# A change to a kernel

A Trainium2 kernel in raw Bass. Each change is traced through the code before it is run; then its result is given, and at the end why.

## The inputs

The reference program's inputs, by name, type and shape:

~~~text
L0_attn_x: float32 [8, 256, 128]
L0_attn_norm_w: float32 [128]
L0_attn_in_proj_w: float32 [772, 128]
L0_attn_conv_w: float32 [256, 4]
L0_attn_conv_b: float32 [256]
L0_attn_A_log: float32 [4]
L0_attn_D: float32 [4]
L0_attn_dt_bias: float32 [4]
L0_attn_out_proj_w: float32 [128, 256]
L0_ffn_norm_gamma: float32 [128]
L0_ffn_slot_norm_gamma: float32 [128]
L0_ffn_slot_embeds: float32 [8, 64, 128]
L0_ffn_w1: float32 [8, 128, 512]
L0_ffn_b1: float32 [8, 512]
L0_ffn_w2: float32 [8, 512, 128]
L0_ffn_b2: float32 [8, 128]
L0_c: float32 [8, 128]
L0_wmod: float32 [128, 768]
~~~

## The kernel

This version passes the check below. Parts that the changes do not touch are left out, as marked.

~~~python
import concourse.bass as bass
from concourse import mybir
from contextlib import ExitStack
def kernel_body(
    nc: bass.Bass,
    x: bass.AP,
    norm_w: bass.AP,
    in_proj_w: bass.AP,
    conv_w: bass.AP,
    conv_b: bass.AP,
    A_log: bass.AP,
    D: bass.AP,
# ... lines 13 to 24 left out
):
# ... lines 26 to 28 left out
    AX = mybir.AxisListType
    B, L, DM = x.shape
    H = A_log.shape[0]
    DI = out_proj_w.shape[1]
    HD = DI // H
    TAPS = conv_w.shape[1]
    E, S, _ = slot_embeds.shape
    HID = w1.shape[2]
    P = 128
    CT = DI // P
    NT = L // P
    SL = E * S
    MT = SL // P
    HC = HID // P
    BP = 2
    TP = BP * NT
    W = BP * L
# ... lines 46 to 54 left out
    with ctx:
# ... lines 56 to 58 left out
        def sem(name, count=1):
            per_pass[name] = count
            return name, [ctx.enter_context(nc.semaphore(f"{name}_{j}")) for j in range(2)]
        def wait(eng, s, j, it, k=None):
            name, sems = s
            n = per_pass[name]
            eng.wait_ge(sems[j], it * n + (n if k is None else k))
# ... lines 66 to 73 left out
        neg_half = sb("neg_half", [P, TP])
# ... lines 75 to 83 left out
        spare = as_loaded[:, (ROW_BLOCKS + 7 + MT + CT) * P:(ROW_BLOCKS + 7 + MT + 2 * CT + 2 * BP * CT) * P]
        spare = spare.rearrange("p (n k d) -> p n k d", k=CT, d=P)
        diag_d = spare[:, 0, :, :]
        wo_gated = [spare[:, 1 + BP * j:1 + BP * (j + 1), :, :] for j in range(2)]
        dt_nat = sb("dt_nat", [H, P])
# ... lines 89 to 95 left out
        blk = sb("blk", [P, 2, H])
        dtb_row = sb("dtb_row", [P, H])
        expA_row = sb("expA_row", [P, H])
        expA_t = sb("expA_t", [P, H])
        RB1, RB2 = 0, E * HC
# ... lines 101 to 103 left out
        VR = RSG + 1
        vec_nat = sb("vec_nat", [VR, P])
        vecT = sb("vecT", [P, VR])
# ... lines 107 to 113 left out
        slotsT = sb("slotsT", [P, E, B, S])
# ... lines 115 to 118 left out
        xin = two("xin", [P, TP, P])
        bst = two("bst", [P, TP, 6])
        mv = two("mv", [P, TP, 2])
        root = two("root", [P, TP])
        ms = two("ms", [P, TP])
        hh = two("hh", [P, TP, P])
        basis = two("basis", [P, TP, P])
        mods_bc = two("mods_bc", [P, BP, 5, P])
        xntok = two("xntok", [P, TP, P])
# ... lines 128 to 133 left out
        dv = two("dv", [P, 8, TP * H])
        Q = two("Q", [P, TP, P], bf16)
        ksm = two("ksm", [P, W], bf16)
        rsm = two("rsm", [P, H, W], bf16)
        gm = two("gm", [P, BP, 3, P])
        seg_e = two("seg_e", [P, 3, 512])
        seg_m = two("seg_m", [P, 3, 512])
        xn2tok = two("xn2tok", [P, TP, P + 1])
        rshift = two("rshift", [P, NT], bf16)
        cshift = two("cshift", [P, MT], bf16)
        rcs = two("rcs", [P, MT])
        lt_sb = [t[:, 0:NT, :] for t in seg_e]
        e_disp = [t[:, 0:NT, :] for t in seg_m]
        dtx = [t[:, :, :].rearrange("p k t -> p (k t)").rearrange("p (t c) -> p t c", t=TP) for t in xcT]
        xn2T = CTr
        slots = [t[:, :].rearrange("p (m d) -> p m d", m=MT) for t in BT]
        bank = [ctx.enter_context(nc.psum_tensor(f"bank{i}", [P, 512], fp32)) for i in range(8)]
        s_c, s_vec, s_wmod, s_wmod_b, s_w, s_dt, s_wo, s_se, s_small = [
            ctx.enter_context(nc.semaphore(n))
            for n in ("s_c", "s_vec", "s_wmod", "s_wmod_b", "s_w", "s_dt", "s_wo", "s_se", "s_small")]
        s_pool = ctx.enter_context(nc.semaphore("s_pool"))
        s_pe0 = ctx.enter_context(nc.semaphore("s_pe0"))
        s_dve0 = ctx.enter_context(nc.semaphore("s_dve0"))
        s_act0 = ctx.enter_context(nc.semaphore("s_act0"))
        s_ready = ctx.enter_context(nc.semaphore("s_ready"))
        s_mod = ctx.enter_context(nc.semaphore("s_mod"))
        s_eo_ones = ctx.enter_context(nc.semaphore("s_eo_ones"))
        x_in = sem("x_in", 16)
# ... lines 162 to 168 stand in the diff
        xnT_ps = sem("xnT_ps")
        xnT_done = sem("xnT_done")
        pool_own = sem("pool_own", 17)
        proj_ps = sem("proj_ps", 5)
        z_ps = sem("z_ps", 2)
        nabs_done = sem("nabs_done")
        edt_done = sem("edt_done")
        rec_done = sem("rec_done")
        xbc_done = sem("xbc_done", 4)
        conv_done = sem("conv_done", 2)
        silu_done = sem("silu_done", 4)
        w_done = sem("w_done")
        cum_ps = sem("cum_ps")
        parts_done = sem("parts_done")
        parts_ps = sem("parts_ps")
        ksm_done = sem("ksm_done")
        rsm_in = sem("rsm_in", 16)
        g_ps = sem("g_ps", 2)
        g_done = sem("g_done", 2)
        xht_ps = sem("xht_ps", 2)
        dtx_done = sem("dtx_done", 2)
        seg_ps = sem("seg_ps", 6)
        seg_done = sem("seg_done", 6)
        m_done = sem("m_done", 6)
        y_ps = sem("y_ps", 2)
        yg_done = sem("yg_done", 2)
# ... lines 195 to 201 stand in the diff
        xn2T_ps = sem("xn2T_ps", 2)
        xn2T_done = sem("xn2T_done", 2)
        lt_ps = sem("lt_ps", 4)
        lt_done = sem("lt_done", 4)
        rshift_done = sem("rshift_done", 2)
        ls_ps = sem("ls_ps", 4)
        cshift_done = sem("cshift_done", 2)
        shift_ps = sem("shift_ps", 8)
        disp_done = sem("disp_done", 4)
        comb_done = sem("comb_done", 4)
        slots_ps = sem("slots_ps", 4)
        slots_done = sem("slots_done", 2)
# ... lines 214 to 219 left out
        w2_sb = two("w2_sb", [P, HC, P])
        act_h = [zsT[0], zsT[1]], [xcT[0], xcT[1]]
        gate_bc = seg_e[0][:, 0:2, :].rearrange("p a (b d) -> p (a b) d", d=P)
        b2_bc = seg_e[0][:, 2, :].rearrange("p (m d) -> p m d", d=P)
        AHEAD, AHEAD_B = 2, B // 2
        w1_ahead = [t[:, :, :].rearrange("p t d -> p (t d)") for t in xntok]
        pre = [t[:, :, :].rearrange("p t d -> p (t d)") for t in xin], [t[:, :] for t in xnT]
        w1_ahead_in = sem("w1_ahead_in", 16)
        pre_ps = sem("pre_ps", HC // 2)
        pre_done = sem("pre_done", HC // 2)
        w1_in = sem("w1_in", 16)
        w2_in = sem("w2_in", 16)
        hid_ps = sem("hid_ps", HC)
        gelu_done = sem("gelu_done", HC)
# ... lines 234 to 243 left out
        PASSES = B // (2 * BP)
        EARLY = B - BP
        VV, NABS, EDT, U, U2, PP, DTH, WD = range(8)
        U4 = NABS
        POOL_VAR1, POOL_MS1, POOL_DT, POOL_BASIS, POOL_VAR, POOL_MS = 1, 2, 2, 13, 14, 16
        N_VEC, N_SMALL = 16 * 6, 16 * (3 + H)
# ... lines 250 to 272 left out
        def tile_cols(t, n=P):
            return slice(t * n, t * n + n)
        block = ctx.enter_context(nc.Block())
        @block.sync
        def _(sp):
            x_v = x.rearrange("b (n p) d -> p (b n) d", p=P)
            out_v = out.rearrange("b (n p) d -> p (b n) d", p=P)
            def load_x(j, it):
                sp.dma_start(xin[j][:, :, :], x_v[:, bass.ds(it * 2 * TP + j * TP, TP), :]).then_inc(x_in[1][j], 16)
# ... lines 282 to 288 left out
            sp.dma_start(dtb_row[:, :],
                         dt_bias.rearrange("(o h) -> o h", o=1).broadcast_to((P, H))).then_inc(s_small, 16)
            sp.dma_start(expA_row[:, :],
                         A_log.rearrange("(o h) -> o h", o=1).broadcast_to((P, H))).then_inc(s_small, 16)
            for h in range(H):
                sp.dma_start(d_col[(h % 2) * HD:(h % 2 + 1) * HD, h // 2:h // 2 + 1],
                             D[h:h + 1].rearrange("(o h) -> o h", o=1).broadcast_to((HD, 1))).then_inc(s_small, 16)
            sp.dma_start(se_nat[:, :, :],
                         slot_embeds.rearrange("(n a) s d -> (a s) n d", a=P // S)).then_inc(s_se, 16)
            sp.dma_start(wo_nat[:, :], out_proj_w).then_inc(s_wo, 16)
            def load_mods(j, it):
                m0 = 2 if it == 0 else 0
                for bi in range(BP):
                    sp.dma_start(mods_bc[j][:, bi, m0:5, :].rearrange("p m d -> p (m d)"),
                                 mod_dram[bass.ds(it * 2 * BP + (j * BP + bi), 1), m0 * P:5 * P].broadcast_to((P, (5 - m0) * P))
# ... lines 304 to 314 left out
            def next_mods(j, it):
                if it == 0:
                    return
                wait_before(sp, h2_done, j, it)
                load_mods(j, it)
            def send_parts(j, it):
# ... lines 321 to 324 left out
                sp.dma_start(rsm[j][0:3, :, :], ksm[j][PART_ROW:PART_ROW + 3 * H, :]).then_inc(rsm_in[1][j], 16)
# ... lines 326 to 329 left out
            def load_w2(j, it):
                sp.dma_start(w2_sb[j][:, :, :],
                             w2[bass.ds(it * 2 + j, 1), :, :].rearrange("o (c p) d -> p (o c) d", p=P)
                             ).then_inc(w2_in[1][j], 16)
            for j in range(2):
                wait(sp, xnT_ps, j, PASSES - 1)
                sp.dma_start(w1_ahead[j], w1[AHEAD + j:AHEAD + j + 1, :, :].rearrange("o d h -> d (o h)")
# ... lines 337 to 344 left out
            for e in range(2):
                sp.dma_start(b2_bc[e * S:(e + 1) * S, :, :],
                             b2.rearrange("(o m e) d -> o e m d", o=1, e=2)[:, e, :, :].broadcast_to((S, MT, P))
                             ).then_inc(s_rows_bc, 16)
            for it in range(E // 2 - 1):
                for j in range(2):
                    wait(sp, hid_ps, j, it)
# ... lines 352 to 364 left out
        def _(pool):
# ... lines 366 to 373 left out
            for j in range(2):
                nc.gpsimd.memset(Q[j][:, :, 0:3], -1.0).then_inc(s_pool, 1)
                nc.gpsimd.memset(Q[j][:, :, 3:P], 0.0).then_inc(s_pool, 1)
                nc.gpsimd.memset(xn2tok[j][:, :, P:P + 1], 1.0).then_inc(s_pool, 1)
            pool.wait_ge(s_pool, 11)
            nc.gpsimd.tensor_copy(ident_b[:, :], ident[:, :]).then_inc(s_pool, 1)
            nc.gpsimd.tensor_single_scalar(neg_ident[:, :], ident[:, :], -1.0, ALU.mult).then_inc(s_pool, 1)
            nc.gpsimd.affine_select(out=future[:, :], in_=future[:, :], compare_op=ALU.is_ge, fill=-1e30, base=0,
                                    pattern=[[1, P]], channel_multiplier=-1).then_inc(s_pool, 1)
            nc.gpsimd.tensor_tensor(blk[:, 0, :], ident[:, PART_ROW:PART_ROW + H],
                                    ident[:, PART_ROW + H:PART_ROW + 2 * H], ALU.add).then_inc(s_pool, 1)
            pool.wait_ge(s_pool, 15)
            nc.gpsimd.tensor_tensor(blk[:, 1, :], blk[:, 0, :],
                                    ident[:, PART_ROW + 2 * H:PART_ROW + 3 * H], ALU.add).then_inc(s_pool, 1)
# ... lines 388 to 392 left out
            def inverse_root(kind, done, at, ready, src, k, tiles):
                def visit(j, it):
                    wait(pool, done, j, it, k)
                    nc.gpsimd.tensor_scalar(root[j][:, tiles], src(j)[:, tiles],
                                            (LN_EPS, RMS_EPS, NORM_FLOOR ** 2 / DM)[kind], None,
                                            ALU.max if kind == 2 else ALU.add).then_inc(pool_own[1][j], 1)
                    wait(pool, pool_own, j, it, at)
                    nc.gpsimd.tensor_tensor(root[j][:, tiles], root[j][:, tiles], neg_half[:, tiles], ALU.pow
                                            ).then_inc(ready[1][j], 1)
# ... lines 402 to 404 left out
            def ms_root(bi):
                return inverse_root(2, ms2_done, POOL_MS + bi, ms_root_done, mean_squares, bi + 1, of_batch(bi))
            def add_basis(j, it):
                wait(pool, h_done, j, it)
                wait(pool, mods_in, j, it)
                for bi in range(BP):
                    t = slice(bi * NT, (bi + 1) * NT)
                    q = nc.gpsimd.tensor_tensor(basis[j][:, t, :], hh[j][:, t, :],
                                                mods_bc[j][:, bi, 2, :].unsqueeze(1).broadcast_to((P, NT, P)), ALU.mult)
                q.then_inc(pool_own[1][j], 1)
                wait(pool, pool_own, j, it, POOL_BASIS)
                nc.gpsimd.tensor_tensor(basis[j][:, :, :], basis[j][:, :, :], xin[j][:, :, :], ALU.add
# ... lines 417 to 419 left out
            def gate_weights(j, it):
# ... lines 421 to 423 left out
                for bi in range(BP):
                    q = nc.gpsimd.tensor_tensor(wo_gated[j][:, bi, :, :], woT[:, :, :],
                                                mods_bc[j][:, bi, 2, :].unsqueeze(1).broadcast_to((P, CT, P)), ALU.mult)
                q.then_inc(basis_done[1][j], 1)
            def softplus(j, it):
                d = dv[j]
# ... lines 430 to 432 left out
                nc.gpsimd.tensor_tensor(d[:, U, :], d[:, U, :], d[:, EDT, :], ALU.mult).then_inc(pool_own[1][j], 1)
                wait(pool, pool_own, j, it, POOL_DT + 2)
                nc.gpsimd.tensor_tensor(d[:, U2, :], d[:, U, :], d[:, U, :], ALU.mult).then_inc(pool_own[1][j], 1)
                wait(pool, pool_own, j, it, POOL_DT + 3)
                nc.gpsimd.tensor_tensor(d[:, U4, :], d[:, U2, :], d[:, U2, :], ALU.mult)
                for k, to in ((0, DTH), (2, EDT), (4, PP)):
                    q = nc.gpsimd.tensor_scalar(d[:, to, :], d[:, U2, :], 2.0 * ATANH[k + 1], 2.0 * ATANH[k],
                                                ALU.mult, ALU.add)
                q.then_inc(pool_own[1][j], 1)
                wait(pool, pool_own, j, it, POOL_DT + 4)
                nc.gpsimd.tensor_tensor(d[:, PP, :], d[:, PP, :], d[:, U4, :], ALU.mult).then_inc(pool_own[1][j], 1)
                wait(pool, pool_own, j, it, POOL_DT + 5)
                nc.gpsimd.tensor_tensor(d[:, PP, :], d[:, PP, :], d[:, EDT, :], ALU.add).then_inc(pool_own[1][j], 1)
                wait(pool, pool_own, j, it, POOL_DT + 6)
                nc.gpsimd.tensor_tensor(d[:, PP, :], d[:, PP, :], d[:, U4, :], ALU.mult).then_inc(pool_own[1][j], 1)
                wait(pool, pool_own, j, it, POOL_DT + 7)
                nc.gpsimd.tensor_tensor(d[:, PP, :], d[:, PP, :], d[:, DTH, :], ALU.add).then_inc(pool_own[1][j], 1)
                wait(pool, pool_own, j, it, POOL_DT + 8)
                nc.gpsimd.tensor_tensor(d[:, PP, :], d[:, PP, :], d[:, U, :], ALU.mult).then_inc(pool_own[1][j], 1)
                wait(pool, pool_own, j, it, POOL_DT + 9)
                nc.gpsimd.tensor_tensor(d[:, DTH, :], d[:, PP, :], d[:, VV, :], ALU.add).then_inc(pool_own[1][j], 1)
# ... lines 454 to 456 left out
                nc.gpsimd.tensor_tensor(d[:, WD, :].rearrange("p (t h) -> p t h", h=H),
                                        d[:, DTH, :].rearrange("p (t h) -> p t h", h=H),
                                        expA_t[:, :].unsqueeze(1).broadcast_to((P, TP, H)), ALU.mult
                                        ).then_inc(w_done[1][j], 1)
            var_root1 = inverse_root(0, var_done, POOL_VAR1, root_done, variances, 1, slice(0, TP))
            ms_root1 = inverse_root(1, ms_done, POOL_MS1, root_done, mean_squares, 1, slice(0, TP))
# ... lines 463 to 470 left out
        def _(pe):
# ... lines 472 to 480 left out
            def first_mods(j):
                o = bank[5 + j][:, :].rearrange("p (b m d) -> p b m d", b=BP, m=2)
                for bi in range(BP):
                    b = j * BP + bi
                    nc.tensor.matmul(o[:, bi, :, :].rearrange("p m d -> p (m d)"), cs[:, b:b + 1].broadcast_to((P, P)),
                                     wmod_sb[:, 0:2 * P], start=bi == 0, stop=False, skip_group_check=True)
                nc.tensor.matmul(o[:, :, 1, :], one.broadcast_to((P, P)), one.unsqueeze(1).broadcast_to((P, BP, P)),
# ... lines 488 to 490 left out
            for n in range(ROW_BLOCKS):
                q = nc.tensor.transpose(bank[1 + n // 4][:, tile_cols(n % 4)], w_nat[:, n, :], ident[:, :])
            pe.wait_ge(s_dt, 16)
            nc.tensor.transpose(bank[2][:, 2 * P:2 * P + H], dt_nat[:, :], ident[0:H, 0:H]).then_inc(s_pe0, 1)
# ... lines 495 to 503 left out
            def t_wo():
                pe.wait_ge(s_dve0, DVE_ROWS)
                pe.wait_ge(s_wo, 16)
                for k in range(CT):
                    q = nc.tensor.transpose(bank[7][:, tile_cols(k)], wo_nat[:, tile_cols(k)], ident[:, :])
                q.then_inc(s_pe0, 1)
            def t_slot_embeds():
                pe.wait_ge(s_act0, ACT_SE_UNIT)
                for m in range(MT):
                    q = nc.tensor.transpose(bank[4][:, tile_cols(m)], se_nat[:, m, :], ident[:, :])
                q.then_inc(s_pe0, 1)
            pe.wait_ge(s_pool, POOL_ALL)
            def t_xn(j, it):
# ... lines 517 to 520 left out
                for t in range(TP):
                    q = nc.tensor.transpose(bank[4 * j + 3][:, tile_cols(t)], xntok[j][:, t, 0:P], ident[:, :])
                q.then_inc(xnT_ps[1][j], 1)
            def t_xn2(bi):
                def visit(j, it):
                    wait(pe, xn2_done, j, it, bi + 1)
                    for n in range(NT):
                        q = nc.tensor.transpose(bank[4 * j + bi][:, L + n * P:L + (n + 1) * P],
                                                xn2tok[j][:, bi * NT + n, 0:P], ident[:, :])
                    q.then_inc(xn2T_ps[1][j], 1)
                return visit
            def project1(j, it):
# ... lines 533 to 536 left out
                for t in range(TP):
                    q = mm(b3[:, t * H:(t + 1) * H], xnT[j][:, tile_cols(t)], winT[:, DT0:ROWS])
# ... lines 539 to 552 left out
            def scores(j, it):
                wait(pe, xbc_done, j, it)
                for bi in range(BP):
# ... lines 556 to 560 left out
            def running_sums(j, it):
# ... lines 562 to 564 left out
                mm(o[:, 0:TP * H], causal[:, :], dv[j][:, WD, :], stop=False)
                w4 = dv[j][:, WD, :].rearrange("p (b n h) -> p b n h", b=BP, n=NT)
                o4 = o[:, 0:TP * H].rearrange("p (b n h) -> p b n h", b=BP, n=NT)
                mm(o4[:, :, 1, :], ones_sq[:, :], w4[:, :, 0, :], start=False).then_inc(cum_ps[1][j], 1)
            def part_rows(j, it):
                wait(pe, parts_done, j, it)
                o = bank[4 * j + 2][:, :].bitcast(bf16)
                for t in range(TP):
                    q = nc.tensor.transpose(o[:, tile_cols(t)], Q[j][:, t, :], ident_b[:, :])
                q.then_inc(parts_ps[1][j], 1)
            def t_xh(j, it):
                for bi in range(BP):
                    wait(pe, g_done, j, it, bi + 1)
                    wait(pe, silu_done, j, it, 4)
                    for n in range(NT):
                        for k in range(CT):
                            t = bi * NT + n
                            q = nc.tensor.transpose(bank[4 * j + bi][:, tile_cols(n * CT + k)],
                                                    xhT[j][:, k, tile_cols(t)], ident[:, :])
                    q.then_inc(xht_ps[1][j], 1)
            def segment(f):
                def visit(j, it):
# ... lines 587 to 600 left out
                    else:
                        mm(o[:, :], ksm[j][:, bi * L + P:bi * L + L],
                           rsm[j][:, :, bi * L + P:(bi + 1) * L], stop=False)
                        mm(o[:, :].rearrange("p (h t) -> p h t", h=H), ident_b[:, :],
                           future[:, :].unsqueeze(1).broadcast_to((P, H, P)), start=False).then_inc(seg_ps[1][j], 1)
                return visit
            def y_of(bi):
                def visit(j, it):
# ... lines 609 to 616 left out
                    for g in range(NT):
                        for h in range(H):
# ... lines 619 to 621 left out
                            else:
                                o, s = o[:, P:L], seg_m[j][:, 2, tile_cols(h)]
# ... lines 624 to 627 left out
            def project_out(bi):
                def visit(j, it):
                    wait(pe, yg_done, j, it, bi + 1)
                    wait(pe, basis_done, j, it)
                    for n in range(NT):
                        t = bi * NT + n
                        for k in range(CT):
                            q = mm(bank[4 * j + bi][:, tile_cols(n)], xhT[j][:, k, tile_cols(t)], wo_gated[j][:, bi, k, :],
# ... lines 636 to 642 left out
            def logits(bi):
                def visit(j, it):
# ... lines 645 to 647 left out
                    else:
                        wait(pe, seg_done, j, it)
                        if it == PASSES - 1:
                            wait(pe, pre_done, j, 0)
                    for n in range(NT):
                        mm(by_token(j, bi, n)[:, :], xn2T[j][:, tile_cols(bi * NT + n)],
                           snT[:, :]).then_inc(lt_ps[1][j], 1)
                return visit
            def t_logits(bi):
                def visit(j, it):
# ... lines 658 to 661 left out
                    wait(pe, lt_done, j, it, 2 * bi + 2)
                    for m in range(MT):
                        o = by_slot(j, bi, m // 2)
                        for n in range(NT):
                            at = (m % 2) * L + n * P
                            q = nc.tensor.matmul(o[:, at:at + P], lt_sb[j][:, n, tile_cols(m)], ident[:, :],
                                                 is_transpose=True, start=at == 0, stop=at == 512 - P,
# ... lines 669 to 672 left out
            def shifts(bi):
                def visit(j, it):
                    wait(pe, rshift_done, j, it, bi + 1)
                    wait(pe, cshift_done, j, it, bi + 1)
                    for n in range(NT):
                        for m in range(MT):
                            q = nc.tensor.matmul(by_token(j, bi, n)[:, tile_cols(m)],
# ... lines 680 to 682 left out
                    for m2 in range(2):
                        for n in range(NT):
                            q = nc.tensor.matmul(by_slot(j, bi, m2)[:, :].rearrange("p (m t) -> p m t", m=2)[:, :, tile_cols(n)],
                                                 rshift[j][:, n:n + 1].broadcast_to((P, P)),
# ... lines 687 to 690 left out
            def fill_slots(bi):
                def visit(j, it):
                    wait(pe, disp_done, j, it, 2 * bi + 2)
                    for m in range(MT):
                        o = by_token(j, bi, m // 2)[:, (m % 2) * (P + 1):(m % 2 + 1) * (P + 1)]
                        for n in range(NT):
                            q = mm(o, e_disp[j][:, n, tile_cols(m)], xn2tok[j][:, bi * NT + n, :],
# ... lines 698 to 701 left out
            def t_slots(bi):
                def visit(j, it):
                    wait(pe, slots_done, j, it, bi + 1)
                    wait(pe, comb_done, j, it, 2 * bi + 2)
                    for m in range(MT):
                        q = nc.tensor.transpose(bank[4 * j + 2][:, tile_cols(m)], slots[j][:, m, :], ident[:, :])
# ... lines 708 to 722 left out
            def ahead_hidden(j):
                def visit():
# ... lines 725 to 728 left out
                    for k in range(HC):
                        q = mm(bank[4 * j + 2 + k // 2][:, tile_cols(k % 2, AHEAD_B * S)], w1_ahead[j][:, tile_cols(k)],
                               slotsT[:, AHEAD + j, 0:AHEAD_B, :].rearrange("p b s -> p (b s)"))
# ... lines 732 to 734 left out
            def early_hidden():
# ... lines 736 to 738 left out
                for k in range(HC):
                    nc.tensor.matmul(bank[k][:, 0:EARLY * S], w1_sb[0][:, tile_cols(k)],
# ... lines 741 to 746 left out
            def hidden(it):
                for j in range(2):
                    wait(pe, w1_in, j, it)
                    e = it * 2 + j
                    b0 = EARLY if e == 0 else AHEAD_B if e in (AHEAD, AHEAD + 1) else 0
                    for k in range(HC):
                        if j == 0:
                            wait_before(pe, gelu_done, 1, it)
                        else:
                            wait(pe, gelu_done, 0, it, k + 1)
                        nc.tensor.matmul(bank[k][:, b0 * S:], w1_sb[j][:, tile_cols(k)],
                                         slotsT[:, it * 2 + j, b0:, :].rearrange("p b s -> p (b s)"),
                                         start=e > 0, stop=True, skip_group_check=True).then_inc(hid_ps[1][j], 1)
            def outputs(it):
                if it >= 2:
# ... lines 762 to 777 stand in the diff
            for it in range(E // 2):
                hidden(it)
                outputs(it)
            def combine(b):
                j, it = b % 2, b // 2
                for n in range(NT):
                    for m in range(MT):
                        q = mm(bank[2 * j + n][:, 0:P + 1], combT[:, b, m, tile_cols(n)], eo[:, b, m, :],
                               start=m == 0, stop=m == MT - 1)
                    q.then_inc(comb_out_ps[1][j], 1)
            pe.wait_ge(s_eo_ones, 1)
            for b in range(B):
                if b % 4 == 0:
# ... lines 791 to 794 left out
        def _(act):
            A = nc.scalar.activation
# ... lines 797 to 799 left out
            A(cs_t[:, :], cT[:, :], ACT.Tanh, scale=0.5).then_inc(s_act0, 1)
            act.dma_start(dt_nat[:, :], in_proj_w[DT0:ROWS, :]).then_inc(s_dt, 16)
            vecs = [
                (RB1, E * HC, b1.rearrange("e (c p) -> (e c) p", p=P)),
# ... lines 804 to 811 left out
            def rsm_rows(j):
                act.wait_ge(s_pool, POOL_ALL)
                return A(rsm[j][:, :, :], blk[:, 1, :].unsqueeze(2).broadcast_to((P, H, W)), ACT.Copy)
            rsm_rows(0)
            def slot_squares():
                act.wait_ge(s_se, 16)
                for m in range(MT):
                    A(se_sq[:, :], se_nat[:, m, :], ACT.Square, scale=float(DM) ** -0.5,
                      accum_out=se_ss[:, m:m + 1]).then_inc(s_act0, 1)
                    act.wait_ge(s_act0, ACT_SE - MT + m + 1)
            def scale_win():
                act.wait_ge(s_dve0, DVE_VEC)
                act.wait_ge(s_pe0, PE_W)
                w = vecT[:, RNW:RNW + 1]
                A(winT[:, 0:512], bank[1][:, :], ACT.Identity, scale=w).then_inc(s_act0, 1)
                A(winT[:, 512:ROWS], bank[2][:, 0:ROWS - 512], ACT.Identity, scale=w).then_inc(s_act0, 1)
            def unit_slots():
                act.wait_ge(s_pool, POOL_SE)
                for m in range(MT):
                    q = A(se_nat[:, m, :], se_nat[:, m, :], ACT.Identity, scale=se_r[:, m:m + 1])
                q.then_inc(s_act0, 1)
            def copy_wo():
                act.wait_ge(s_pe0, PE_WO)
                A(woT[:, :, :], bank[7][:, 0:CT * P].rearrange("p (k d) -> p k d", k=CT), ACT.Copy).then_inc(s_act0, 1)
            def copy_sn():
                act.wait_ge(s_dve0, DVE_G)
                act.wait_ge(s_pe0, PE_SE)
                A(snT[:, :], bank[4][:, :], ACT.Identity, scale=g_all[:, :]).then_inc(s_act0, 1)
            def small_rows():
                act.wait_ge(s_small, N_SMALL)
                A(expA_t[:, :], expA_row[:, :], ACT.Exp)
                for k in range(CT):
                    q = A(diag_d[:, k, :], ident[:, :], ACT.Identity, scale=d_col[:, k:k + 1])
# ... lines 845 to 862 stand in the diff
                A(xnT[j][:, :], bank[4 * j + 3][:, :], ACT.Copy).then_inc(xnT_done[1][j], 1)
            def copy_xn2T(bi):
                def visit(j, it):
                    wait(act, xn2T_ps, j, it, bi + 1)
                    A(xn2T[j][:, bi * L:(bi + 1) * L], bank[4 * j + bi][:, L:2 * L], ACT.Copy
                      ).then_inc(xn2T_done[1][j], 1)
                return visit
            def first_tap(j, it):
                for k in range(CT):
                    wait(act, proj_ps, j, it, k + 2)
                    A(xcT[j][:, k, :], bank[4 * j + k][:, :], ACT.Identity, bias=vecT[:, RCB + k:RCB + k + 1],
                      scale=convw[:, k, TAPS - 1:TAPS]).then_inc(xbc_done[1][j], 1)
                wait(act, proj_ps, j, it, 4)
                A(BT[j][:, :], bank[4 * j + 2][:, :], ACT.Copy).then_inc(xbc_done[1][j], 1)
            def exp_dt(j, it):
                wait(act, nabs_done, j, it)
                A(dv[j][:, EDT, :], dv[j][:, NABS, :], ACT.Exp).then_inc(edt_done[1][j], 1)
            def copy_c(j, it):
                wait(act, proj_ps, j, it, 5)
                A(CTr[j][:, :], bank[4 * j + 3][:, :], ACT.Copy).then_inc(xbc_done[1][j], 1)
            def silu_z(k):
                def visit(j, it):
                    wait(act, z_ps, j, it, k + 1)
                    A(zsT[j][:, k, :], bank[4 * j + 2 + k][:, :], ACT.Silu).then_inc(silu_done[1][j], 1)
                return visit
            def silu_x(k):
                def visit(j, it):
                    wait(act, conv_done, j, it, k + 1)
                    A(xhT[j][:, k, :], xcT[j][:, k, :], ACT.Silu).then_inc(silu_done[1][j], 1)
                return visit
            def copy_scores(j, it):
                for bi in range(BP):
                    wait(act, g_ps, j, it, bi + 1)
                    A(gm[j][:, bi, :, :].rearrange("p n t -> p (n t)"), bank[4 * j + bi][:, 0:3 * P], ACT.Copy
                      ).then_inc(g_done[1][j], 1)
            def copy_parts(j, it):
                wait(act, parts_ps, j, it)
                A(ksm[j][:, :], bank[4 * j + 2][:, :].bitcast(bf16)[:, 0:W], ACT.Copy).then_inc(ksm_done[1][j], 1)
            def decay(f):
                def visit(j, it):
# ... lines 903 to 905 left out
                    A(seg_e[j][:, f % 3, :], bank[4 * j + 2 + f % 2][:, :], ACT.Exp).then_inc(seg_done[1][j], 1)
                return visit
            def copy_logits(bi):
                def visit(j, it):
                    for n in range(NT):
                        wait(act, lt_ps, j, it, 2 * bi + n + 1)
                        A(lt_sb[j][:, n, :], bank[4 * j + (2, 0)[bi] + n][:, :], ACT.Copy).then_inc(lt_done[1][j], 1)
                return visit
            def exps(bi):
                def visit(j, it):
                    for n in range(NT):
                        wait(act, shift_ps, j, it, 4 * bi + n + 1)
                        A(e_disp[j][:, n, :], bank[4 * j + (2, 0)[bi] + n][:, :], ACT.Exp).then_inc(disp_done[1][j], 1)
                    for m2 in range(2):
                        wait(act, shift_ps, j, it, 4 * bi + NT + m2 + 1)
                        A(combT[:, mods(j, it, bi), 2 * m2:2 * m2 + 2, :].rearrange("p b m t -> p (b m t)"),
                          bank[4 * j + (0, 2)[bi] + m2][:, :], ACT.Exp).then_inc(comb_done[1][j], 1)
                return visit
            def copy_slotsT(bi):
                def visit(j, it):
                    wait(act, slotsT_ps, j, it, bi + 1)
                    A(slotsT[:, :, mods(j, it, bi), :].rearrange("p e b s -> p e (b s)"),
                      bank[4 * j + 2][:, :].rearrange("p (e s) -> p e s", e=E),
                      ACT.Identity, scale=vecT[:, RG:RG + 1]).then_inc(slotsT_done[1][j], 1)
                return visit
            def copy_ahead(j):
                def visit():
                    for n in range(HC // 2):
# ... lines 934 to 936 left out
                        A(pre[j][n], bank[4 * j + 2 + n][:, :], ACT.Copy).then_inc(pre_done[1][j], 1)
                return visit
            visits = [((0, 6, 53, 56), mean_squares1), ((3, 12, 61, 65), copy_xnT), ((7, 14, 63, 68), exp_dt),
                      ((8, 15, 64, 69), first_tap), ((9, 17, 66, 73), copy_c), ((16, 22, 70, 76), silu_z(0)),
                      ((18, 24, 71, 78), silu_z(1)), ((19, 25, 72, 79), silu_x(0)), ((20, 26, 74, 80), silu_x(1)),
                      ((21, 29, 75, 83), copy_scores), ((23, 31, 77, 85), copy_parts), ((27, 33, 81, 87), decay(0)),
                      ((28, 34, 82, 88), decay(1)), ((30, 35, 84, 89), decay(2)), ((32, 38, 86, 92), decay(3)),
                      ((36, 39, 90, 93), decay(4)), ((37, 40, 91, 94), decay(5)),
                      ((41, 42, 95, 98), mean_squares2(0)), ((43, 47, 96, 101), mean_squares2(1)),
                      ((44, 48, 97, 102), copy_xn2T(0)), ((45, 49, 99, 103), copy_logits(0)),
                      ((46, 50, 100, 104), copy_xn2T(1)), ((51, 52, 105, 106), exps(0)),
                      ((54, 57, 107, 109), copy_logits(1)), ((55, 58, 108, 110), copy_slotsT(0)),
                      ((59, 60, 111, 112), exps(1)), ((62, 67, 113, 114), copy_slotsT(1))]
# ... lines 950 to 970 stand in the diff
            n0 = [0]
            def step0(q):
                n0[0] += 1
                q.then_inc(s_dve0, 1)
                dve.wait_ge(s_dve0, n0[0])
            dve.wait_ge(s_pe0, PE_C)
            step0(V.tensor_copy(cT[:, :], bank[0][:, P:P + B]))
            assert n0[0] == DVE_C
            dve.wait_ge(s_act0, ACT_TANH)
            step0(V.scalar_tensor_tensor(cs[:, :], cs_t[:, :], 1.0, cT[:, :], ALU.add, ALU.mult))
            step0(V.tensor_scalar(cs[:, :], cs[:, :], 0.5, None, ALU.mult))
            assert n0[0] == DVE_CS
# ... lines 983 to 988 left out
            def x1_tile(j, it, t, n=1):
                return x1tok[:, bass.ds(it * 2 * TP + (j * TP + t), n), :]
            def layer_input(layer, j, it, t):
                if layer == 0:
                    return xin[j][:, t, :]
                return x1_tile(j, it, t).rearrange("p t d -> p (t d)")
            def statistics_of(j, it, layer, tiles, own, done_signal):
                for t in tiles:
                    q = V.bn_stats(bst[j][:, t, :], layer_input(layer, j, it, t))
                step(j, it, q, own)
                for t in tiles:
                    q = V.bn_aggr(mv[j][:, t, :], bst[j][:, t, :])
                q.then_inc(done_signal[1][j], 1)
            def statistics1(j, it):
                wait(dve, x_in, j, it)
                statistics_of(j, it, 0, range(TP), own_norm1, var_done)
# ... lines 1005 to 1011 left out
            def vectors():
                dve.wait_ge(s_pe0, PE_VEC)
                step0(V.tensor_copy(vecT[:, :], bank[0][:, 0:VR]))
                assert n0[0] == DVE_VEC
                step0(V.tensor_tensor(g_all[:, :], vecT[:, RG:RG + 1], vecT[:, RSG:RSG + 1], ALU.mult))
                assert n0[0] == DVE_G
            def gate_of(g, sg):
                step0(V.tensor_scalar(sg, g, 0.0, 2.0, ALU.is_ge, ALU.mult))
                V.tensor_scalar(sg, sg, 1.0, None, ALU.subtract)
                step0(V.scalar_tensor_tensor(g, g, -1.0, g, ALU.mult, ALU.max))
                step0(V.tensor_scalar(g, g, 0.25, None, ALU.max))
                step0(V.tensor_tensor(g, g, sg, ALU.mult))
            def rows_of_mods():
                dve.wait_ge(s_pe0, PE_ROWS)
                for g, o in ((0, bank[7]), (1, bank[4])):
                    q = V.tensor_copy(mod_rows[:, 3 * g:3 * g + 3, :], o[0:B, 0:3 * P].rearrange("b (m d) -> b m d", m=3))
                step0(q)
                assert n0[0] == DVE_ROWS
                gate_of(mod_rows[:, 2:6:3, :], sgn_r[:, :, :])
                assert n0[0] == DVE_GATED
            def small_vectors():
                dve.wait_ge(s_small, N_SMALL)
                dve.wait_ge(s_pool, POOL_ALL)
            def mod_of(j, it, bi, m):
                if it == 0 and m < 2:
                    return bank[5 + j][:, (2 * bi + m) * P:(2 * bi + m + 1) * P]
                return mods_bc[j][:, bi, m, :]
            def centre(j, it, layer, batches, own):
                for bi in batches:
                    for t in range(bi * NT, (bi + 1) * NT):
# ... lines 1042 to 1053 stand in the diff
                else:
                    dve.wait_ge(s_pe0, PE_MOD[j])
                wait(dve, var_done, j, it)
# ... lines 1057 to 1067 stand in the diff
                V.tensor_tensor(xntok[j][:, :, :], hh[j][:, :, :], root[j][:, :].unsqueeze(2).broadcast_to((P, TP, P)),
                                ALU.mult).then_inc(xn_done[1][j], 1)
            def unit2(bi):
                def visit(j, it):
                    wait(dve, ms_root_done, j, it, bi + 1)
                    V.tensor_tensor(xn2tok[j][:, of_batch(bi), 0:P], hh[j][:, of_batch(bi), :],
                                    root[j][:, of_batch(bi)].unsqueeze(2).broadcast_to((P, NT, P)), ALU.mult
                                    ).then_inc(xn2_done[1][j], 1)
                return visit
            def dt_in(j, it):
                wait(dve, proj_ps, j, it, 1)
                d = dv[j]
                step(j, it, V.tensor_tensor(d[:, VV, :].rearrange("p (t h) -> p t h", h=H),
                                            bank[4 * j + 3][:, 0:TP * H].rearrange("p (t h) -> p t h", h=H),
                                            dtb_row[:, :].unsqueeze(1).broadcast_to((P, TP, H)), ALU.add))
                V.scalar_tensor_tensor(d[:, NABS, :], d[:, VV, :], -1.0, d[:, VV, :], ALU.mult, ALU.min
                                       ).then_inc(nabs_done[1][j], 1)
            def softplus_steps(j, it):
                wait(dve, edt_done, j, it)
                d = dv[j]
                yield V.tensor_scalar(d[:, U, :], d[:, EDT, :], 2.0, None, ALU.add)
                V.reciprocal(d[:, U, :], d[:, U, :]).then_inc(rec_done[1][j], 1)
            def conv_steps(j, it):
                for k in range(CT):
                    wait(dve, xbc_done, j, it, k + 1)
                    acc = xcT[j][:, k, :].rearrange("p (b t) -> p b t", b=BP)
                    src = bank[4 * j + k][:, :].rearrange("p (b t) -> p b t", b=BP)
                    for back in range(1, TAPS):
                        q = V.scalar_tensor_tensor(acc[:, :, back:L], src[:, :, 0:L - back],
                                                   convw[:, k, TAPS - 1 - back:TAPS - back],
                                                   acc[:, :, back:L], ALU.mult, ALU.add)
# ... lines 1099 to 1108 left out
                            continue
                        if last[n]:
                            wait(dve, own_rest, j, it, last[n])
                        last[n] = 0
                        try:
                            q = next(chains[n])
                        except StopIteration:
                            chains[n] = None
                            continue
                        if q is not None:
                            done[j][name] = done[j][name] % per_pass[name] + 1
                            last[n] = done[j][name]
                            q.then_inc(sems[j], 1)
# ... lines 1122 to 1128 stand in the diff
                step(j, it, V.tensor_tensor(r, cum, part(0), ALU.subtract))
                step(j, it, V.tensor_copy(part(1), r))
                step(j, it, V.tensor_tensor(r, r, part(1), ALU.subtract))
                V.tensor_copy(part(2), r).then_inc(parts_done[1][j], 1)
            def dt_times_x(j, it):
                for bi in range(BP):
                    wait(dve, xht_ps, j, it, bi + 1)
                    V.tensor_tensor(
                        dtx[j][:, bi * NT:(bi + 1) * NT, :].rearrange("p t (h d) -> p (t h) d", h=H),
                        bank[4 * j + bi][:, :].rearrange("p (g d) -> p g d", d=HD),
                        dv[j][:, DTH, bi * NT * H:(bi + 1) * NT * H].unsqueeze(2).broadcast_to((P, NT * H, HD)),
                        ALU.mult).then_inc(dtx_done[1][j], 1)
            def weigh(f):
                def visit(j, it):
# ... lines 1143 to 1148 left out
                    else:
                        n, s = H, gm[j][:, bi, 2, :]
                    w = 512 // n
                    V.tensor_tensor(seg_m[j][:, g, :].rearrange("p (h t) -> p h t", h=n),
                                    seg_e[j][:, g, :].rearrange("p (h t) -> p h t", h=n),
                                    s.unsqueeze(1).broadcast_to((P, n, w)), ALU.mult).then_inc(m_done[1][j], 1)
                return visit
            def gate(bi):
                def visit(j, it):
                    wait(dve, y_ps, j, it, bi + 1)
                    v = (slice(None), slice(None), slice(bi * L, (bi + 1) * L))
                    V.tensor_tensor(xhT[j][v], bank[4 * j + bi][:, :].rearrange("p (k t) -> p k t", k=CT), zsT[j][v],
                                    ALU.mult).then_inc(yg_done[1][j], 1)
                return visit
            def x1(bi):
                def visit(j, it):
                    wait(dve, basis_done, j, it, 1)
                    wait(dve, o_ps, j, it, bi + 1)
                    step(j, it, V.tensor_tensor(x1_tile(j, it, bi * NT, NT),
                                                bank[4 * j + bi][:, 0:L].rearrange("p (t d) -> p t d", t=NT),
                                                basis[j][:, of_batch(bi), :], ALU.add))
# ... lines 1170 to 1178 stand in the diff
                    for m2 in range(2):
                        wait(dve, ls_ps, j, it, 2 * bi + m2 + 1)
                        with nc.allow_low_precision("the shift of a softmax"):
                            q = V.reduce_max(cshift[j][:, 2 * m2:2 * m2 + 2],
                                             bank[4 * j + (0, 2)[bi] + m2][:, :].rearrange("p (m t) -> p m t", m=2), AX.X)
                    q.then_inc(cshift_done[1][j], 1)
                return visit
            def norm_slots(bi):
                def visit(j, it):
                    ps = [bank[4 * j + (2, 0)[bi] + m2][:, 0:2 * (P + 1)].rearrange("p (m d) -> p m d", m=2) for m2 in range(2)]
                    for m2 in range(2):
                        wait(dve, slots_ps, j, it, 2 * bi + m2 + 1)
                        q = V.reciprocal(rcs[j][:, 2 * m2:2 * m2 + 2], ps[m2][:, :, P])
                    step(j, it, q)
                    for m2 in range(2):
                        q = V.tensor_tensor(slots[j][:, 2 * m2:2 * m2 + 2, :], ps[m2][:, :, 0:P],
                                            rcs[j][:, 2 * m2:2 * m2 + 2].unsqueeze(2).broadcast_to((P, 2, P)), ALU.mult)
# ... lines 1196 to 1211 left out
            for it in range(E // 2):
                for g in range(2):
                    dve.wait_ge(eo_ps, 2 * it + g + 1)
                    o = eo[:, 4 * g:4 * g + 4, it, 0:P]
                    V.tensor_tensor(o, bank[4 + 2 * (it % 2) + g][:, :].rearrange("p (b d) -> p b d", d=P),
                                    b2_bc[:, it, :].unsqueeze(1).broadcast_to((P, 4, P)), ALU.add).then_inc(eo_sum, 1)
                    dve.wait_ge(eo_sum, 2 * it + g + 1)
                    V.tensor_tensor(o, o, gate_bc[:, 4 * g:4 * g + 4, :], ALU.mult).then_inc(eo_done, 1)
            for it in range(B // 2):
                for j in range(2):
                    for n in range(NT):
# ... lines 1223 to 1225 left out
                        V.reciprocal(rden[j][:, n:n + 1], ps[:, P:P + 1]).then_inc(rden_done, 1)
                        dve.wait_ge(rden_done, t + 1)
                        V.scalar_tensor_tensor(x1tok[:, t, :], ps[:, 0:P], rden[j][:, n:n + 1],
                                               x1tok[:, t, :], ALU.mult, ALU.add).then_inc(y_out[1][j], 1)
# ... lines 1230 to 1248 left out
~~~

## The check

Each version is built for the chip and then run in the instruction-level simulator with its race detector on. The run must end, and the outputs must be finite and agree with the reference within bounds. A version can fail by a data race, a semaphore race, a deadlock, NaN or inf, wrong values, a read of memory that it has not written, or a refusal by the build. The simulator fills memory that was never written with NaN and refuses most reads of bytes that still belong to an earlier tile. The race detector takes semaphore waits and drains, with what follows from them, as order. Queue order serves between TensorE's matmuls and transposes, except in the row-tile case below; on another engine it does not order a compute instruction's write after an earlier compute instruction's read, whatever the distance. It also counts as data races, when nothing orders them, two engines on one PSUM bank and 32-partition quadrant, reads included; two matmuls from different row tiles of one tiling mode into one bank and quadrant; and two Pool instructions in which different Q7 cores both read or both write the same 16 partitions, the cores being counted from each operand's start partition. A wait on an engine's compute instruction covers its earlier compute instructions. Most reads of SBUF or PSUM bytes last written under another tensor's name are refused, padding included.

## Change 1, to the kernel above

~~~diff
--- before.py
+++ after.py
@@ -162,7 +162,7 @@
         mods_in = sem("mods_in", 16 * BP)
         var_done = sem("var_done")
         root_done = sem("root_done", 2)
-        h_done = sem("h_done")
+        h_done = sem("h_done", TP)
         ms_done = sem("ms_done")
         basis_done = sem("basis_done", 2)
         xn_done = sem("xn_done")
@@ -195,7 +195,7 @@
         o_ps = sem("o_ps", 2)
         var2_done = sem("var2_done", 2)
         var_root_done = sem("var_root_done", 2)
-        h2_done = sem("h2_done", 2)
+        h2_done = sem("h2_done", TP)
         ms2_done = sem("ms2_done", 2)
         ms_root_done = sem("ms_root_done", 2)
         xn2_done = sem("xn2_done", 2)
@@ -762,16 +762,27 @@
                     pe.wait_ge(eo_done, 2 * (it - 1))
                 for g in range(2):
                     o = bank[4 + 2 * (it % 2) + g]
+                    ahead = it == AHEAD // 2 and g == 0
                     for k in range(HC):
                         if g == 0:
                             for j in range(2):
                                 wait(pe, w2_in, j, it)
+                                if ahead:
+                                    wait(pe, pre_done, j, 0, HC // 2 + k + 1)
+                                else:
+                                    wait(pe, gelu_done, j, it, k + 1)
+                        elif ahead:
+                            for j in range(2):
                                 wait(pe, gelu_done, j, it, k + 1)
                         for b in range(4):
                             for j in range(2):
                                 at = (4 * g + b) * S
+                                if ahead:
+                                    h = pre[j][k // 2][:, k % 2 * AHEAD_B * S + at:k % 2 * AHEAD_B * S + at + S]
+                                else:
+                                    h = act_h[j][k // 2][:, k % 2, at:at + S]
                                 q = nc.tensor.matmul(o[j * S:(j + 1) * S, tile_cols(b)],
-                                                     act_h[j][k // 2][:, k % 2, at:at + S], w2_sb[j][:, k, :],
+                                                     h, w2_sb[j][:, k, :],
                                                      start=k == 0 and b == 0, stop=k == HC - 1,
                                                      skip_group_check=True)
                     q.then_inc(eo_ps, 1)
@@ -845,18 +856,17 @@
                 q.then_inc(s_act0, 1)
             def mods(j, it, bi):
                 return bass.ds(it * 2 * BP + j * BP + bi, 1)
-            def squares(j, unused, tiles):
+            def squares(j, it, unused, tiles, ready):
                 for t in tiles:
+                    wait(act, ready, j, it, t + 1)
                     q = A(unused[:, t, 0:P], hh[j][:, t, :], ACT.Square, scale=float(DM) ** -0.5,
                           accum_out=ms[j][:, t:t + 1])
                 return q
             def mean_squares1(j, it):
-                wait(act, h_done, j, it)
-                squares(j, xntok[j], range(TP)).then_inc(ms_done[1][j], 1)
+                squares(j, it, xntok[j], range(TP), h_done).then_inc(ms_done[1][j], 1)
             def mean_squares2(bi):
                 def visit(j, it):
-                    wait(act, h2_done, j, it, bi + 1)
-                    squares(j, xn2tok[j], range(bi * NT, (bi + 1) * NT)).then_inc(ms2_done[1][j], 1)
+                    squares(j, it, xn2tok[j], range(bi * NT, (bi + 1) * NT), h2_done).then_inc(ms2_done[1][j], 1)
                 return visit
             def copy_xnT(j, it):
                 wait(act, xnT_ps, j, it)
@@ -950,21 +960,28 @@
             pipeline(act, visits, once=[(1, scale_win), (2, slot_squares), (4, unit_slots), (5, small_rows),
                                         (10, copy_wo), (11, copy_sn), (13, lambda: rsm_rows(1).then_inc(s_act0, 1)),
                                         (97.5, copy_ahead(0)), (101.5, copy_ahead(1))])
+            def b1_of(e, k):
+                return vecT[:, RB1 + e * HC + k:RB1 + e * HC + k + 1]
+            def gelus_ahead():
+                for j in range(2):
+                    for k in range(HC):
+                        h = pre[j][k // 2][:, tile_cols(k % 2, AHEAD_B * S)]
+                        wait(act, pre_done, j, 0, k // 2 + 1)
+                        A(h, h, ACT.Gelu, bias=b1_of(AHEAD + j, k)).then_inc(pre_done[1][j], 1)
             def gelus(it):
                 for j in range(2):
                     e = it * 2 + j
-                    b1_of = [vecT[:, RB1 + e * HC + k:RB1 + e * HC + k + 1] for k in range(HC)]
+                    at = AHEAD_B * S if e in (AHEAD, AHEAD + 1) else 0
                     for k in range(HC):
-                        o, at = act_h[j][k // 2][:, k % 2, :], 0
+                        wait(act, hid_ps, j, it, k + 1)
                         if it:
                             act.wait_ge(eo_ps, 2 * it)
-                        if e in (AHEAD, AHEAD + 1):
-                            at = AHEAD_B * S
-                            A(o[:, 0:at], pre[j][k // 2][:, tile_cols(k % 2, at)], ACT.Gelu, bias=b1_of[k])
-                        wait(act, hid_ps, j, it, k + 1)
-                        A(o[:, at:], bank[k][:, at:], ACT.Gelu, bias=b1_of[k]).then_inc(gelu_done[1][j], 1)
+                        A(act_h[j][k // 2][:, k % 2, at:], bank[k][:, at:], ACT.Gelu, bias=b1_of(e, k)
+                          ).then_inc(gelu_done[1][j], 1)
             for it in range(E // 2):
                 gelus(it)
+                if it == 0:
+                    gelus_ahead()
         @block.vector
         def _(dve):
             V = nc.vector
@@ -1042,12 +1059,12 @@
                         q = V.scalar_tensor_tensor(hh[j][:, t, :], layer_input(layer, j, it, t), mv[j][:, t, 0:1],
                                                    mod_of(j, it, bi, 3 * layer + 1), ALU.subtract, ALU.mult)
                 step(j, it, q, own)
-            def modulation(j, it, layer, batches):
+            def modulation(j, it, layer, batches, ready):
                 for bi in batches:
                     for t in range(bi * NT, (bi + 1) * NT):
                         q = V.scalar_tensor_tensor(hh[j][:, t, :], hh[j][:, t, :], root[j][:, t:t + 1],
-                                                   mod_of(j, it, bi, 3 * layer), ALU.mult, ALU.add)
-                return q
+                                                   mod_of(j, it, bi, 3 * layer), ALU.mult, ALU.add
+                                                   ).then_inc(ready[1][j], 1)
             def centre1(j, it):
                 if it:
                     wait(dve, mods_in, j, it)
@@ -1057,11 +1074,11 @@
                 centre(j, it, 0, range(BP), own_norm1)
             def modulate1(j, it):
                 wait(dve, root_done, j, it, 1)
-                modulation(j, it, 0, range(BP)).then_inc(h_done[1][j], 1)
+                modulation(j, it, 0, range(BP), h_done)
             def modulate2(bi):
                 def visit(j, it):
                     wait(dve, var_root_done, j, it, bi + 1)
-                    modulation(j, it, 1, [bi]).then_inc(h2_done[1][j], 1)
+                    modulation(j, it, 1, [bi], h2_done)
                 return visit
             def unit1(j, it):
                 wait(dve, root_done, j, it, 2)
@@ -1122,7 +1139,7 @@
             def parts(j, it):
                 wait(dve, cum_ps, j, it)
                 cum = bank[4 * j + 2][:, 0:TP * H].rearrange("p (t h) -> p t h", h=H)
-                r = bank[4 * j + 2][:, TP * H:2 * TP * H].rearrange("p (t h) -> p t h", h=H)
+                r = dv[j][:, PP, :].rearrange("p (t h) -> p t h", h=H)
                 def part(i):
                     return Q[j][:, :, PART_ROW + i * H:PART_ROW + (i + 1) * H]
                 step(j, it, V.tensor_copy(part(0), cum))
@@ -1170,9 +1187,11 @@
                 return visit
             def token_max(bi):
                 def visit(j, it):
-                    wait(dve, lt_done, j, it, 2 * bi + 2)
-                    with nc.allow_low_precision("the shift of a softmax"):
-                        V.reduce_max(rshift[j][:, :], lt_sb[j][:, :, :], AX.X).then_inc(rshift_done[1][j], 1)
+                    for n in range(NT):
+                        wait(dve, lt_ps, j, it, 2 * bi + n + 1)
+                        with nc.allow_low_precision("the shift of a softmax"):
+                            q = V.reduce_max(rshift[j][:, n:n + 1], bank[4 * j + (2, 0)[bi] + n][:, :], AX.X)
+                    q.then_inc(rshift_done[1][j], 1)
                 return visit
             def slot_max(bi):
                 def visit(j, it):
~~~

### Trace

1. Hunks in order.
 - `h_done` goes from 1 to `TP` per pass, and `h2_done` from 2 to `TP`.
 - `outputs(it)`: for the pair AHEAD, AHEAD+1 and g = 0, the stationary operand is `pre` instead of `act_h`, with waits on `pre_done`.
 - `squares`: one wait per token tile on `h_done` or `h2_done`.
 - `gelus_ahead` is new: Gelu in place in `pre` (`xin`, `xnT`), counted on `pre_done`. `gelus` keeps only the `at:` columns for those experts.
 - `modulation` increments once per tile, and `modulate1`/`modulate2` follow it.
 - `parts`: the remainder `r` moves from bank 4j+2 to `dv[j][:, PP, :]`.
 - `token_max`: reads PSUM banks 4j+(2,0)[bi]+n behind `lt_ps`, where it read `lt_sb` behind `lt_done`.

2. Sizes. `bank[k][:, b0 * S:]` takes B*S columns and `combT`/`slotsT` go by b. The eo banks are 4 to 7, with four batches each of P = 128 columns, so B = 8. With 512 columns per bank, S = 64. `hid` uses banks 0 up to HC-1 below the eo banks, so HC = 4. BP = 2 and TP = 4, so NT = 2 and L = 256. AHEAD = 2 and AHEAD_B = 4, so PASSES = 2.

3. `h_done`/`h2_done` counts. `modulation` over `range(BP)` gives 4 increments for layer 0. For layer 1, [0] gives tiles 0,1 and [1] gives tiles 2,3, so 4 in all. `squares` waits it*4+t+1, which is tile t's own increment on the one in-order Vector queue. `add_basis` uses `wait(pool, h_done, j, it)` with k = None, so 4, and all tiles are in. `wait_before(sp, h2_done, j, it)` is called without k. Its body is left out, but `per_pass` supplies the count to `wait`. These counts agree.

4. Does an early square meet a write of the same tile? Tile t of `hh` is written in place by its own modulation, which carries the increment, and later tiles are other bytes. The square's junk output goes to `xntok[:, t]` or `xn2tok[:, t, 0:P]`. The Vector instruction that carries the awaited increment comes after everything the Vector engine had issued before this modulation, and a wait on an instruction covers its earlier ones. Closed.

5. `pre_done` values. `copy_ahead(j)` brings 1, 2 and `gelus_ahead` brings 3, 4, 5, 6. PE waits HC//2+k+1 = 3, 4, 5, 6 for k = 0..3. Can another increment meet the wait `pre_done >= 2` of k = 2? Both copies and all Gelus are on ScalarE, which is a strict FIFO, and both copies are issued in the pipeline before `gelus(0)`. The order of increments is therefore fixed: copy 0, copy 1, Gelu 0. PE's older wait in `logits` for 2 is unaffected, because value 2 is still the second copy.

6. Shapes and bytes in `pre`. For k, `k % 2 * 256 + at` with at = 0, 64, 128, 192 lies in 0..511, inside the 512-column tiles. `tile_cols(k % 2, 256)` in `gelus_ahead` is the same half. In-place Gelu on one instruction has equal addresses. M = 64 and K = 128 match the `w2_sb` rows. For g = 1, at = 256..448, which `gelus` writes from `at = 256`, and PE waits `gelu_done` k+1 in the `elif ahead` arm. The untouched `act_h` columns 0:256 are not read at it = 1.

7. Deadlock check. ACT order is gelus(0), gelus_ahead, gelus(1). gelus(1) needs `hid_ps` of hidden(1) and `eo_ps >= 2` from outputs(0). PE runs hidden(0), outputs(0), hidden(1), outputs(1). outputs(0) needs only gelus(0), hidden(1) j = 0 needs gelus(0) of j = 1, and outputs(1) g = 0 needs gelus_ahead. No cycle. For other `it` both groups are covered by `gelu_done` in g = 0.

8. `parts` scratch. `PP` is last touched by Pool: read for `d[:, DTH, :]` at the end of softplus. The later Pool product carries `w_done`, the `running_sums` matmul reads `WD`, and its `cum_ps` is what `parts` waits on. The next pass's Pool write of PP follows `rec_done`, issued by the Vector engine after this `parts`. The view is TP*H elements, as before, and `r` is written before it is read. Legal and ordered.

9. `token_max`, new read. bi = 0, n = 0, j = 0: VectorE waits `lt_ps` 1 and reads all of bank 2. On ScalarE `copy_logits(0)` does `wait(act, lt_ps, j, it, 2 * bi + n + 1)` and `A(lt_sb[j][:, n, :], bank[4 * j + (2, 0)[bi] + n][:, :], ...)`: the same wait value and the same bank 2, all 128 partitions. For n = 1 both wait 2 and read bank 3. For bi = 1 both read banks 4j+0 and 4j+1. The output count is still right: one `rshift_done` per bi, and each reduction is [P, 512] to [P, 1].

10. Does anything else order these two reads? Before, `wait(dve, lt_done, j, it, 2 * bi + 2)` put the Vector read after both copies, and it read SBUF. That wait is gone. PE's `t_logits` waits `lt_done`, so a Vector wait on `ls_ps` in `slot_max` would carry the order if `slot_max(bi)` were placed ahead of `token_max(bi)`. The Vector visit list is left out. In the other direction, ScalarE's wait on `shift_ps` in `exps` reaches `rshift_done`, but it comes after `copy_logits`. The Trainium skill's PSUM page says ScalarE and VectorE on one bank and quadrant at once collide, reads against reads included, and the check counts that as a race.

11. PE side of the same banks. `shifts` waits `rshift_done` and `cshift_done` before writing `by_token`, so a Vector read against a TensorE write is closed. Only the ScalarE/VectorE pair stays open.

12. Weighing. The counting changes, the `pre` path and the PP scratch close. The printed lines release `token_max` and `copy_logits` on the same `lt_ps` value onto the same full bank with no edge between them. Only a hidden visit order that puts a later Vector wait first could supply one. The forecast is a PSUM bank conflict between ScalarE and VectorE, at the first logits of pass 0.

Verdict before the run: it fails with a data race (chance of passing: 10 in 100).

### Result

The version failed with a data race.

~~~text
PsumBankConflict: PSUM bank conflict (core 0): Activation READ(bank2) and the earlier DVE READ(bank2) both use PSUM bank 2, partitions 0-31, and nothing orders them: the earlier instruction is DVE instruction #135 and engine Activation is only synchronized with DVE instructions through #124.
Prior Instruction I-2515 : DVE TensorReduce wait:S[lt_ps_0]>=1 out=[dt.bfloat16@rshift0_set:[[2, 128], [1, 1]]] in=[dt.float32@bank2_set:[[512, 128], [1, 512]]] op=AluOpType.max axis=AxisListType.X 
Current Instruction I-1901 : ACT Activation wait:S[lt_ps_0]>=1 out=[dt.float32@seg_e0_set:[[1536, 128], [1, 512]]] in=[dt.float32@bank2_set:[[512, 128], [1, 512]], 0, 1, 0] func=ActivationFunctionType.Copy  update:S[lt_done_0]++1
~~~

## Trying a fix

Steps 9 and 10 found this. The earlier instruction, DVE #135 (I-2515), is `token_max`; the current Activation I-1901 is `copy_logits`. Both wait `lt_ps_0` >= 1 and read bank 2; Activation knows DVE only through #124. The repair needs one edge per bank: `lt_done` supplies it and keeps the PSUM read.

~~~diff
--- before.py
+++ after.py
@@ -1189,5 +1189,5 @@
                 def visit(j, it):
                     for n in range(NT):
-                        wait(dve, lt_ps, j, it, 2 * bi + n + 1)
+                        wait(dve, lt_done, j, it, 2 * bi + n + 1)
                         with nc.allow_low_precision("the shift of a softmax"):
                             q = V.reduce_max(rshift[j][:, n:n + 1], bank[4 * j + (2, 0)[bi] + n][:, :], AX.X)
~~~

Increment 2 * bi + n + 1 of `lt_done` belongs to the copy of exactly the bank that the reduction reads, for both values of `bi`. TensorE overwrites that bank in `shifts` only behind `rshift_done`, and `exps` follows through `shift_ps`. The count per pass stays 4, and Vector waited on `lt_done` before the change, so no new cycle appears. What remains is a fault in the `pre` path or the `PP` scratch that this stop may have hidden. Chance of passing: 88 in 100.

The patched version failed with a data race.

~~~text
RaceCondition: Single-core race (core 0)
READ(xcT0) without proper synchronization with prior op WRITE(xcT0) which is Activation instruction #223, but this READ is only synchronized with Activation instructions through #222.
Prior Instruction I-2200 : ACT Activation wait:S[eo_ps]>=2 out=[dt.float32@xcT0_set+256:[[1024, 128], [1, 256]]] in=[dt.float32@bank0_set+256:[[512, 128], [1, 256]], dt.float32@vecT_set+12:[[45, 128], [1, 1]], 1, 0] func=ActivationFunctionType.Gelu  update:S[gelu_done_1]++1
Current Instruction I-1442 :  PE Matmult out=[dt.float32@bank7_set+32768:[[512, 64], [1, 128]]] in=[dt.float32@w2_sb1_set:[[512, 128], [1, 128]], dt.float32@xcT0_set+256:[[1024, 128], [1, 64]]] start_tensor_calc=True stop_tensor_calc=False tile_size=(128, 64) tile_position=(0, 64) 
~~~

### A second try, on top of the first

The bank 2 conflict is gone; another fault that it hid now shows. In `outputs(1)`, g = 1, k = 0, j = 1, at = 256, PE I-1442 reads `xcT0` from column 256 into bank 7 (4 + 2 + 1). Activation #223 (I-2200) wrote it in `gelus(1)`, signalling `gelu_done_1`. PE is synchronized only through #222, the last Gelu of j = 0, which `hidden(1)` awaits. The change defines `ahead` as `it == AHEAD // 2 and g == 0`, so `elif ahead:`, reached only when g is not 0, never runs. Step 6 took that arm as live and step 12 closed the `pre` path on it. The repair can make PE wait for `gelu_done` k + 1 of both experts at g = 1. Testing `it` alone in the arm does that; widening `ahead` would wrongly send g = 1 to `pre`.

~~~diff
--- before.py
+++ after.py
@@ -772,5 +772,5 @@
                                 else:
                                     wait(pe, gelu_done, j, it, k + 1)
-                        elif ahead:
+                        elif it == AHEAD // 2:
                             for j in range(2):
                                 wait(pe, gelu_done, j, it, k + 1)
~~~

At it = 1 and g = 1 each k now waits for the Gelu of both experts before reading columns 256 to 511. Those Gelus need `hid_ps` of `hidden(1)` and `eo_ps` >= 2 from `outputs(0)`, both issued earlier on PE, so no cycle arises. For other pairs, g = 0 already waits on `gelu_done`. The order after `outputs(1)` returns to what it was, as PE then has every Gelu of the pair. A later hidden fault is the remaining risk. Chance of passing: 90 in 100.

The patched version passed the check.

The runs bear out both hunks: the first removed the bank conflict, and the second the race on `xcT0`, though the second was tested only on top of the first. The patch cures both faults, not run on a chip. It gives up the overlap of a bank's reduction with its copy but keeps the PSUM read, the `pre` operands and the finer counts. What the first try says of `shifts` and `exps` rests partly on left-out lines, since the body of `by_token` and the increments of `shift_ps` are not printed.

## Why change 1 failed

The first fault is decided by the check's PSUM rule: two engines on one bank and quadrant need an order, reads against reads included. In the passing kernel the `lt_done` wait and the read of `lt_sb` protected these lines.

The second fault is a missing order of a read after a write on another engine: a TensorE operand in SBUF needs a wait that covers the ScalarE instruction that wrote it. In the passing kernel the g = 0 waits on `gelu_done` covered g = 1 as well; change 1 sent g = 0 of this pair to `pre_done` and left g = 1 without its own.

On a chip the two bank reads do harm when they overlap, which their common release makes likely. The Trainium skill's page "PSUM — Partial Sum Buffer" measured such a pair as `PSUM_COLLISION`, status 1004, mostly with wrong data. A matmul that runs ahead of the Gelu would take old bytes of `act_h`.

The trace in hindsight. For the first fault step 9 decided it, joined by step 10's account of the lost `lt_done` wait. Step 10 left one doubt, that a hidden Vector visit order might put an earlier `ls_ps` wait first; the first message settles it for the first visit.

Step 6 is false where it says that PE waits `gelu_done` k+1 in the `elif ahead` arm for g = 1, because `ahead` includes `g == 0`. Step 12 repeats the error by counting the `pre` path as closed. The failing version's run stopped too early to show this; the run of the first try did.

Step 8 rested partly on left-out lines, since the Pool wait on `rec_done` and the TensorE wait on `w_done` are not printed, and step 3 on the unprinted body of `wait_before`. The patched version keeps the counting and `PP` changes, and its run reports no fault in them, as far as the simulator goes.

To carry over. When a reader is moved from an SBUF copy to the PSUM bank behind it, check that something orders the new read against the copy's own read of that bank; two waits on the same semaphore value do not. Two reads of one bank and quadrant by ScalarE and VectorE need an order between them. When a wait is moved into a new branch, check that its condition can be true there.
